# A change to a kernel

A Trainium2 kernel in raw Bass. Each change is traced through the code before it is run; then its result is given, and at the end why.

## The inputs

The reference program's inputs, by name, type and shape:

~~~text
L0_attn_x: float32 [2, 1024, 128]
L0_attn_W_q: float32 [128, 128]
L0_attn_W_k: float32 [128, 128]
L0_attn_W_v: float32 [128, 128]
L0_attn_W_o: float32 [128, 128]
L0_ffn_ln_gamma: float32 [128]
L0_ffn_ln_beta: float32 [128]
L0_ffn_fc1_q: int32 [128, 512]
L0_ffn_fc1_scales: float32 [1, 512]
L0_ffn_fc1_bias: float32 [512]
L0_ffn_fc2_q: int32 [512, 128]
L0_ffn_fc2_scales: float32 [4, 128]
L0_ffn_fc2_bias: float32 [128]
L1_attn_ln_gamma: float32 [128]
L1_attn_ln_beta: float32 [128]
L1_attn_Wq: float32 [128, 128]
L1_attn_bq: float32 [128]
L1_attn_Wk: float32 [128, 128]
L1_attn_bk: float32 [128]
L1_attn_Wv: float32 [128, 128]
L1_attn_bv: float32 [128]
L1_attn_Wo: float32 [128, 128]
L1_attn_bo: float32 [128]
L1_attn_mu: float32 [1, 1, 1, 1]
L1_ffn_w_gate: int32 [384, 128]
L1_ffn_w_up: int32 [384, 128]
L1_ffn_w_down: int32 [128, 384]
L2_attn_norm1_g: float32 [128]
L2_attn_norm1_b: float32 [128]
L2_attn_qkv_w: float32 [384, 128]
L2_attn_proj_w: float32 [128, 128]
L2_attn_proj_b: float32 [128]
L2_attn_norm2_g: float32 [128]
L2_attn_norm2_b: float32 [128]
L2_attn_fc1_w: float32 [512, 128]
L2_attn_fc1_b: float32 [512]
L2_attn_fc2_w: float32 [128, 512]
L2_attn_fc2_b: float32 [128]
L2_ffn_gate_w: float32 [16, 128]
L2_ffn_gate_bias: float32 [16]
L2_ffn_gate_proj: float32 [16, 176, 128]
L2_ffn_up_proj: float32 [16, 176, 128]
L2_ffn_down_proj: float32 [16, 128, 176]
L2_ffn_shared_gate_w: float32 [352, 128]
L2_ffn_shared_up_w: float32 [352, 128]
L2_ffn_shared_down_w: float32 [128, 352]
L3_attn_Wq: float32 [128, 128]
L3_attn_bq: float32 [128]
L3_attn_Wk: float32 [128, 128]
L3_attn_bk: float32 [128]
L3_attn_Wv: float32 [128, 128]
L3_attn_bv: float32 [128]
L3_attn_Wo: float32 [128, 128]
L3_attn_bo: float32 [128]
L3_ffn_Wr: float32 [128, 8]
L3_ffn_br: float32 [8]
L3_ffn_W1: float32 [8, 128, 512]
L3_ffn_b1: float32 [8, 512]
L3_ffn_W2: float32 [8, 512, 128]
L3_ffn_b2: float32 [8, 128]
~~~

## The kernel

This version passes the check below. Parts that the changes do not touch are left out, as marked.

~~~python
import concourse.bass as bass
from concourse import mybir
from contextlib import ExitStack
F32 = mybir.dt.float32
BF16 = mybir.dt.bfloat16
F32R = mybir.dt.float32r
I32 = mybir.dt.int32
ALU = mybir.AluOpType
ACT = mybir.ActivationFunctionType
AX = mybir.AxisListType
P = 128
D = 128
B = 2
S = 1024
TOK = B * S
NT = TOK // P
CH = 512
NC = TOK // CH
TPC = CH // P
H = 16
HD = D // H
HG = 4
NG = B * H // HG
KT = S // P
QH = S // CH
VC = 16
# ... lines 27 to 32 stand in the diff
BF16_ONE = 0x3F80
SCORE_SCALE = float(HD) ** -0.5
EPS = 1e-5
EPS2 = {1: 1e-5, 2: 1e-6}
# ... lines 37 to 39 left out
NARENA = 32768
# ... lines 41 to 50 left out
def sandwich(nc, x, w, cols, rows, rope, fc1q, fc2q, s2row, l1int, l2fc, r2w, r2b, moe2, moe2sel,
             r3w, r3b, moe3a, moe3b, consts, out):
    ctx = ExitStack()
    with ctx:
        def sb(name, shape, dt=F32):
            return ctx.enter_context(nc.sbuf_tensor(name, shape, dt))
        def sem(name):
            return ctx.enter_context(nc.semaphore(name))
        X = sb("X", [P, TOK])
        XH = sb("XH", [P, TOK])
        XN = sb("XN", [P, TOK])
        with nc.sbuf_tensor("SHARED", [P, NARENA + TOK], F32) as shared:
            pass
        ROUNDED = [(a, b, sb(f"ROUNDED{a}", [P, b - a], F32R)) for a, b in zip(PIECES, PIECES[1:])]
        ARENA, hT = shared[:, 0:NARENA], shared[:, NARENA:NARENA + TOK]
        QS = [sb(f"QS{i}", [P, 2, S], BF16) for i in range(2)]
# ... lines 67 to 76 stand in the diff
        C = sb("C", [P, NCOLS])
# ... lines 78 to 85 stand in the diff
        SDY, SDX, SDK = sb("SDY", [P, NT]), sb("SDX", [P, NT]), sb("SDK", [P, NT])
        RSY, RSX, RSK = sb("RSY", [P, NT]), sb("RSX", [P, NT]), sb("RSK", [P, NT])
        NBY, NBX = sb("NBY", [P, NT]), sb("NBX", [P, NT])
        ZERO = sb("ZERO", [P, 32])
        EPSC = sb("EPSC", [P, 3])
        PS = ctx.enter_context(nc.psum_tensor("PS", [P, 8 * CH], F32))
        def bank(i, a=0, b=CH):
            return PS[:, i * CH + a:i * CH + b]
# ... lines 94 to 108 left out
        def rounded(at, n):
            a, b, piece = [x for x in ROUNDED if x[0] <= at < x[1]][0]
            assert at + n <= b
            return piece[:, at - a:at - a + n]
        hR = rounded(NARENA, TOK)
        PB = [arena(2048 * i, 2048).rearrange("p (h q) -> p h q", h=HG) for i in range(3)]
# ... lines 115 to 126 stand in the diff
        rope_in = sem("rope_in")
        cbase = sem("cbase")
        v_own = sem("v_own")
        p_own = sem("p_own")
# ... lines 131 to 141 left out
        class Own:
            def __init__(self, eng, s):
                self.eng, self.s, self.n = eng, s, 0
# ... lines 145 to 152 left out
        class Edge:
            def __init__(self, y=None, y0=0, y_at=4, add=None, inner=False, turn=True, eps2=None,
                         keep=False, scale=1.0, bias=None, split=False):
                self.y, self.y0, self.y_at, self.add, self.inner = y, y0, y_at, add, inner
                self.turn, self.eps2, self.keep, self.scale, self.bias = turn, eps2, keep, scale, bias
                self.split = split
                self.norm_y = y is not None and not inner
                self.n_y, self.n_x = n_edge
                n_edge[0] += NC * self.norm_y
                n_edge[1] += NC * turn
# ... lines 163 to 176 left out
        def dve_edge(dve, own, e):
            def y_stats(c):
# ... lines 179 to 182 left out
                src = (lambda t: tile(XH, t)) if e.add is not None else (lambda t: tile(Yp, t))
                dve_stats(dve, own, STY, MVY, src, c).then_inc(y_var, 1)
# ... lines 185 to 220 left out
        def act_edge(act, e):
# ... lines 222 to 229 left out
            def y_roots(c):
                act.wait_ge(y_var, e.n_y + c + 1)
                root(SDY, MVY, c, EPSC[:, 0:1]).then_inc(y_root, 1)
            def y_apply(c):
                act.wait_ge(y_scale, e.n_y + c + 1)
                apply(Yp if e.add is None else XH, RSY, NBY, c).then_inc(y_norm, 1)
# ... lines 236 to 278 left out
                then(NC - 1)
        A = {}
        BASE = 1
        def sems(L, names):
# ... lines 283 to 289 stand in the diff
            if isinstance(g, int):
                return v[g, hh]
            return v[bass.ds(g, 1), hh].rearrange("g r p n -> (g r) p n")
        def gcols(buf, g, a, b):
            if isinstance(g, int):
                return buf[:, g * 256 + a:g * 256 + b]
            return buf[:, bass.ds(g * 256 + a, b - a)]
        def group_place(g, qh):
            v = AT[:, :].rearrange("p (b a i g e) -> p b a g i e", b=B, a=QH, i=TPC, g=HG)
            if isinstance(g, int):
                w = v[:, g // HG, qh, g % HG]
            else:
                w = v[:, bass.ds(g // HG, 1), qh, bass.ds(g % HG, 1)].rearrange("p b g i e -> p (b g i) e")
            return w.rearrange("p i (h d) -> p i h d", h=HG)
# ... lines 304 to 314 left out
        def act_values(act, L):
            dst = Vall[:, :].rearrange("p (b g k e) -> p b g k e", b=B, g=HG, k=KT)
            for c in range(NC):
                act.wait_ge(A[L, "vt"], c + 1)
                k0 = (c % QH) * TPC
                act.activation(dst[:, c // QH, :, k0:k0 + TPC, :],
                               bank(4 + c).rearrange("p (k g e) -> p g k e", k=TPC, g=HG), ACT.Copy)\
                   .then_inc(A[L, "vall"], 1)
        def pool_group_values(pool, L, g, par):
            pool.tensor_copy(Vg[par][:, :, :, 0:HD],
                             gcols(Vall, g, 0, 256).rearrange("p (k h d) -> p k h d", k=KT, h=HG))\
                .then_inc(A[L, "vg"], 1)
        def pe_project(pe, L, mats):
            for c in range(NC):
                if c == 1:
                    pe.wait_ge(A[L, "vall"], NC)
# ... lines 331 to 335 left out
                ins.then_inc(A[L, "proj"], 1)
        def dve_rope(dve, L):
            for i in range(2 * NC):
                c, m = divmod(i, 2)
                pos = slice((c % QH) * CH, (c % QH) * CH + CH)
                dve.wait_ge(A[L, "proj"], c + 1)
# ... lines 342 to 344 left out
                dve.tensor_tensor(TB, bank(4 * (c % 2) + 2 * m + 1), SIN[:, pos], ALU.mult)\
                   .then_inc(A[L, "rope"], 1)
                dve.wait_ge(A[L, "rope"], i + 1)
                if i >= 2:
                    dve.wait_ge(A[L, "part2"], i - 1)
                dve.tensor_tensor(QF[m], TA, TB, ALU.add).then_inc(A[L, "qf"], 1)
        def act_split_one(act, L, i):
# ... lines 352 to 354 left out
            act.activation(dst[:, 0], QF[m], ACT.Copy).then_inc(A[L, "part0"], 1)
            act.wait_ge(A[L, "res"], i + 1)
            act.activation(dst[:, 1], QF[m], ACT.Copy).then_inc(A[L, "part1"], 1)
# ... lines 358 to 360 left out
        def act_bias_split(act, L):
            for i in range(2 * NC):
                c, m = divmod(i, 2)
                act.wait_ge(A[L, "proj"], c + 1)
                if i >= 2:
                    act.wait_ge(A[L, "part2"], i - 1)
# ... lines 367 to 369 left out
        def split(eng, L):
            for i in range(2 * NC):
                c, m = divmod(i, 2)
                dst = PARTS[:, m, :, c * CH:(c + 1) * CH]
                eng.wait_ge(A[L, "part0"], i + 1)
                eng.tensor_tensor(QF[m], QF[m], dst[:, 0], ALU.subtract).then_inc(A[L, "res"], 1)
                eng.wait_ge(A[L, "res"], i + 1)
                eng.wait_ge(A[L, "part1"], i + 1)
                eng.tensor_tensor(dst[:, 2], QF[m], dst[:, 1], ALU.subtract)\
                   .then_inc(A[L, "part2"], 1)
        def sp_stack(sp, L, b):
            sp.wait_ge(A[L, "part2"], 2 * QH * (b + 1))
            for m, (dst, parts) in enumerate(((qx, Q_PART), (kx, K_PART))):
                for t, part in enumerate(parts):
                    sp.dma_start(dst[b * H:(b + 1) * H, t * HD:(t + 1) * HD, :],
                                 PARTS[:, m, part, b * S:(b + 1) * S]).then_inc(A[L, "q_wr"], 16)
            sp.wait_ge(A[L, "q_wr"], 16 * 2 * TERMS * (b + 1))
        def sp_stacks(sp, L):
            sp_stack(sp, L, 0)
            sp_load_group(sp, L, 0, 0)
            sp_stack(sp, L, 1)
            sp.wait_ge(A[L, "pads1"], 4)
        def sp_load_group(sp, L, g, par):
            for hh in range(2):
                keys = KZ[par].rearrange("r (p x) n -> r x p n", x=2)[:, hh]
                for dst, rows, src in ((QS[par], ROWS + SHIFT, qx), (keys, ROWS, kx)):
                    sp.dma_start(dst[64 * hh:64 * hh + rows, :, :], group_rows(src, g, hh))\
                      .then_inc(A[L, f"ld{par}"], 16)
        LD = 64
        def pool_key_pads(pool, keys, ready):
            keys = keys.rearrange("r (p x) n -> r x p n", x=2)
            for hh in range(2):
                other = 64 - 64 * hh
                pool.memset(keys[other:other + 64, hh], 0.0).then_inc(ready, 1)
                pool.wait_ge(ready, 2 * hh + 1)
                pool.memset(keys[64 * hh + 32:64 * hh + 64, hh], 1.0).then_inc(ready, 1)
                pool.wait_ge(ready, 2 * hh + 2)
        def act_out(act, L, g, qh, pv):
            act.wait_ge(A[L, "pv"], pv)
            act.wait_ge(A[L, "ot"], BASE + QH * g + qh)
            act.activation(OS[:, :], bank(6), ACT.Copy).then_inc(A[L, "o_sb"], 1)
        def pe_out(pe, L, g, qh):
            pe.wait_ge(A[L, "o_sb"], BASE + QH * g + qh + 1)
            pe.wait_ge(A[L, "ot_free"], BASE + QH * g + qh)
            for i in range(TPC):
                ins = pe.transpose(bank(7, i * P, i * P + P), OS[:, i * P:i * P + P], ident[:, :])
            ins.then_inc(A[L, "ot"], 1)
        def dve_out(dve, own, L, g, qh):
# ... lines 418 to 430 stand in the diff
                    ins.then_inc(A[L, "aT"], 1)
            for t in range(NT):
                if t % TPC == 0:
                    pe.wait_ge(A[L, "aTs"], t // TPC + 1)
                pe_y(pe, t, [(tile(hT, t), W[:, WM[out_w], :])], bias)
        def pe_y(pe, t, pairs, bias, at=4 * CH, ready=None):
# ... lines 437 to 441 left out
            if t % TPC == TPC - 1:
                ins.then_inc(ready or y_ready, 1)
        def act_attention_end(act, L):
            for c in range(NC):
                act.wait_ge(A[L, "aT"], c + 1)
# ... lines 447 to 595 stand in the diff
                step(2 * i + 1, 1, i, True)
            step(NG - 2, 0, NG // 2 - 1, True)
            step(NG - 1, 1, NG // 2 - 1, False)
        NW2 = QH * KT
        NUP = 2 * KT
        NU2 = 4 * NUP
        RING = 8
        LAG = 4
        PV2, MUL2 = KT, RING
# ... lines 605 to 608 left out
        def pe_pair(pe, g, par, qh, second, j):
            kt, p = divmod(j, 2)
            v = unit_no(qh, second, j)
            at = (v % 3) * 2 * CH
# ... lines 613 to 618 left out
        def pe_weighted2(pe, g, par, qh, kt):
            pe.wait_ge(A[1, "mul"], MUL2 + 2 * (NW2 * g + KT * qh + kt) + 2)
            if kt == 0:
                pe.wait_ge(A[1, "o_sb"], BASE + QH * g + qh)
                pe.wait_ge(A[1, "vg"], g + 1)
# ... lines 624 to 626 left out
            ins.then_inc(A[1, "pv"], 1)
        def pe_first_pass(pe, g, par, qh, last=None):
# ... lines 629 to 641 left out
        def pe_gated(pe, g, par, i, more):
# ... lines 643 to 645 left out
            if more:
                pe.wait_ge(A[1, f"ld{1 - par}"], LD * (i + 1 + par))
# ... lines 648 to 652 left out
        def unit_weights(j):
            kt, p = divmod(j, 2)
            return EX[:, kt, 2 * p:2 * p + 2, :].rearrange("p h q -> p (h q)")
        def act_factor(act, dst, v, exp):
            src = PS[:, (v % 3) * 2 * CH:(v % 3) * 2 * CH + 2 * CH]
# ... lines 658 to 689 left out
                dve.tensor_copy(OS[:, :], bank(6)).then_inc(A[1, "o_sb"], 1)
# ... lines 691 to 766 left out
        def act_ffn(act, n, hid, func, scale, bias):
            for c in range(NC):
                if c >= 2:
                    act.wait_ge(y_ready, YB[n] + c - 1)
                for m in range(4):
                    act.wait_ge(A[n, "f_mm"], 4 * c + m + 1)
                    act.activation(hid[c % 2][:, m, :], bank(m), func, bias=bias(m),
                                   scale=scale(m) if scale else 1.0).then_inc(A[n, "f_act"], 1)
# ... lines 775 to 779 left out
        for nm in ("w", "mm", "sg", "mul"):
# ... lines 781 to 938 left out
        def dve_top_k(dve, own, vals, e, k, sel, best, tmp):
# ... lines 940 to 948 left out
            src, dst, n = a, b, 1
            while n < e:
                dve.tensor_copy(dst[:, :, 0:n], src[:, :, 0:n])
                own.link(dve.tensor_tensor(dst[:, :, n:e], src[:, :, n:e], src[:, :, 0:e - n], ALU.add))
                src, dst = dst, (c if dst is b else b)
# ... lines 954 to 1035 left out
        for nm in ("htl", "w", "w_own", "gm", "um", "sg", "t", "p", "hi", "h", "dm", "ot"):
# ... lines 1037 to 1044 left out
        for nm in ("htl", "w", "w_own"):
# ... lines 1046 to 1130 left out
        for nm in ("hm", "ge", "hi", "lo", "w2", "wr", "ye", "ca", "cb", "cc", "acc"):
# ... lines 1132 to 1173 left out
        def pe_moe7(pe):
# ... lines 1175 to 1177 left out
            def second(c, m):
# ... lines 1179 to 1182 left out
                at = slice(m * D, m * D + D)
                pe_parts(pe, bank(4 + e % 2), (M3BH[:, at], M3BL[:, at]), (HG7[m % 4], HL7[m % 4]),
                         k == 0, k == 3).then_inc(A[7, "w2"], 1)
            with pe.Fori(0, NC) as c:
                x = (chunk(hR, c), chunk(HTL[7], c))
                for m in range(STEPS7):
# ... lines 1189 to 1192 left out
                    if m < M7:
                        at = slice(m * P, m * P + P)
# ... lines 1195 to 1203 left out
        def act_moe7(act):
            with act.Fori(0, NC) as c:
                for m in range(STEPS7):
# ... lines 1207 to 1211 left out
                    if 1 <= m < M7 + 1:
# ... lines 1213 to 1215 left out
                        act.activation(HG7[n % 4], GE7[n % 4], ACT.Copy).then_inc(A[7, "hi"], 1)
                    e = (m - 7) // 4
                    if m % 4 == 3 and 0 <= e < E3:
                        act.wait_ge(A[7, "w2"], BASE + M7 * c + 4 * e + 4)
# ... lines 1220 to 1222 left out
        def dve_moe7(dve):
            def station(c, e, k):
                n = E3 * c + e
                if k == 0:
                    dve.wait_ge(A[7, "ye"], BASE + n + 1)
                    dve.wait_ge(A[7, "cb"], BASE + n)
                    dve.tensor_scalar(CA7, YE7[e % 2], 0.0, None, ALU.max).then_inc(A[7, "ca"], 1)
                elif k == 1:
                    dve.wait_ge(A[7, "ca"], n + 1)
                    dve.wait_ge(A[7, "cc"], BASE + n)
                    dve.scalar_tensor_tensor(out=CB7, in0=YE7[e % 2], scalar=0.0, in1=CA7,
                                             op0=ALU.min, op1=ALU.add).then_inc(A[7, "cb"], 1)
                elif k == 2:
                    dve.wait_ge(A[7, "cb"], BASE + n + 1)
                    dve.wait_ge(A[7, "wr"], n + 1)
                    dve.wait_ge(A[7, "acc"], BASE + n)
                    dst = chunk(ACC7, c) if e == 0 else CC7
                    dve.tensor_tensor(dst, CB7, bank(6 + e % 2), ALU.mult).then_inc(A[7, "cc"], 1)
                else:
                    dve.wait_ge(A[7, "cc"], BASE + n + 1)
# ... lines 1243 to 1247 left out
            with dve.Fori(0, NC) as c:
                for m in range(STEPS7):
                    if m < M7:
                        dve.wait_ge(A[7, "hi"], M7 * c + m + 1)
                        dve.wait_ge(A[7, "w2"], BASE + M7 * c + (m - 3 if m >= 4 else 0))
                        dve.tensor_tensor(HL7[m % 4], GE7[m % 4], HG7[m % 4].bitcast(F32), ALU.subtract)\
                           .then_inc(A[7, "lo"], 1)
# ... lines 1255 to 1276 left out
        def _(sp):
            xv = x.rearrange("b (k p) d -> p (b k) d", p=P)
            Xv = X[:, :].rearrange("p (t d) -> p t d", d=D)
            for c in range(NC):
                k = slice(c * TPC, c * TPC + TPC)
                sp.dma_start(Xv[:, k], xv[:, k]).then_inc(x_in[c], 16)
# ... lines 1283 to 1301 stand in the diff
                    sp.wait_ge(A[1, "pv"], NW2 * g + PV2)
                    sp_load_group(sp, 1, g + 1, 1 - par)
            over_groups(sp, load_next)
            sp_late(sp)
# ... lines 1306 to 1312 left out
        def _(pool):
            pool.memset(ident[:, :], 0.0).then_inc(p_own, 1)
            pool.memset(identb[:, :], 0.0).then_inc(p_own, 1)
            pool.memset(ones1[:, :], 1.0).then_inc(cbase, 1)
            pool.wait_ge(p_own, 2)
            for m in (ident, identb):
                pool.affine_select(out=m[:, :], in_=m[:, :], compare_op=ALU.not_equal, fill=1.0,
                                   base=0, pattern=[[-1, P]], channel_multiplier=1).then_inc(cbase, 1)
            for par in range(2):
                pool.memset(Vg[par][:, :, :, HD:VC], 0.0).then_inc(p_own, 1)
                pool.wait_ge(p_own, 3 + par)
# ... lines 1324 to 1348 stand in the diff
            late(pool, 3)
            pool_split_weights(pool, 7, ((M3A, M3AH, M3AL), (M3B, M3BH, M3BL)))
            pool_rest_of_h(pool, 7)
        @block.tensor
        def _(pe):
# ... lines 1354 to 1370 stand in the diff
            pe_ffn(pe, 1, turned(1), FW1, FW2, HID0, RW["fc2b"])
            pe_edge(pe, edges[2])
            pe_values(pe, 1, turned(2), RW["bv1"])
            pe_project(pe, 1, ("q1", "k1"))
            pe.wait_ge(A[1, "qf"], 2 * NC)
            pe.wait_ge(A[1, "ld0"], LD)
# ... lines 1377 to 1393 left out
            pe_linear_plain(pe, 6, WM["o3"], RW["bo3"])
            pe_edge(pe, edges[7], pe_logits(pe, 7, R3W, E3))
            pe_turn_weights(pe, 7, CWB7, 3 * E3)
            pe_moe7(pe)
# ... lines 1398 to 1408 stand in the diff
            act_edge(act, edges[2])
            act_values(act, 1)
            act_bias_split(act, 1)
            act_first_pass(act, 0, 0)
            over_groups(act, lambda g, par, i, more: act_gated(act, g, more))
# ... lines 1414 to 1432 left out
            act_turn_weights(act, 7, 3 * E3)
            act_moe7(act)
            act_edge(act, edges["end"])
# ... lines 1436 to 1458 stand in the diff
            split(dve, 1)
            dve.memset(R4[:, 0, 0:1], 0.0).then_inc(A[1, "pv"], PV2)
            dve.memset(R4[:, 0, 1:2], 0.0).then_inc(A[1, "mul"], MUL2)
            dve.memset(R4[:, 0, 2:3], 0.0).then_inc(A[1, "s_act"], 1)
            over_groups(dve, lambda g, par, i, more: dve_gated(dve, own, g))
            dve_edge(dve, own, edges[3])
            dve.wait_ge(late_in[0], 16 * N_LATE[0])
            dve.tensor_scalar(LF, LI, 1.0 / 127.0, None, ALU.mult).then_inc(A[3, "w"], 1)
# ... lines 1467 to 1485 left out
def layout(inputs):
# ... lines 1487 to 1489 left out
    T = lambda a: a.T
# ... lines 1491 to 1508 left out
    rows = np.concatenate([f["L0_ffn_fc2_bias"], f["L1_attn_bv"], f["L1_attn_bo"], f["L2_attn_proj_b"],
                           f["L2_attn_fc2_b"], f["L3_attn_bk"], f["L3_attn_bv"], f["L3_attn_bo"]])[None]
    assert rows.shape == (1, NROWS)
    inv = np.float32(10000.0) ** (np.float32(-2.0) * np.arange(HD // 2, dtype=np.float32) / np.float32(HD))
    ang = np.arange(S, dtype=np.float32)[:, None] * inv[None, :]
    d = np.arange(D) % HD
# ... lines 1515 to 1523 stand in the diff
    s2row = np.broadcast_to(f["L0_ffn_fc2_scales"].reshape(1, -1), (P, F3))
    l1int = np.concatenate([T(f["L1_ffn_w_gate"]), T(f["L1_ffn_w_up"]), tiles(T(f["L1_ffn_w_down"]))], 1)
    l2fc = np.concatenate([T(f["L2_attn_fc1_w"]), tiles(T(f["L2_attn_fc2_w"]))], 1)
    r2w = np.concatenate([T(f["L2_ffn_gate_w"]), np.broadcast_to(f["L2_ffn_gate_bias"][None], (P, E2)),
                          f["L3_ffn_Wr"], np.broadcast_to(f["L3_ffn_br"][None], (P, E3))], 1)
# ... lines 1529 to 1570 left out
~~~

## The check

Each version is built for the chip and then run in the instruction-level simulator with its race detector on. The run must end, and the outputs must be finite and agree with the reference within bounds. A version can fail by a data race, a semaphore race, a deadlock, NaN or inf, wrong values, a read of memory that it has not written, or a refusal by the build. The simulator fills memory that was never written with NaN and refuses most reads of bytes that still belong to an earlier tile.

## Change 1, to the kernel above

~~~diff
--- before.py
+++ after.py
@@ -27,6 +27,7 @@
 TERMS = 6
 ROWS = TERMS * HD
 SHIFT = 3
+SHIFT0 = 2
 Q_PART = (0, 0, 0, 1, 1, 2)
 K_PART = (0, 1, 2, 0, 1, 0)
 BF16_BIG = 0xF180
@@ -67,10 +68,10 @@
         KZ = [sb("KZ0", [P, HG, S], BF16)[:, :, :], hT[:, :].bitcast(BF16).rearrange("p (h n) -> p h n", h=HG)]
         Vg = [sb(f"Vg{i}", [P, KT, HG, VC]) for i in range(2)]
         OS = sb("OS", [P, CH])
-        NM = [sb(f"NM{i}", [P, HG * KT]) for i in range(2)]
-        NR = sb("NR", [P, HG * KT])
-        NB = [sb(f"NB{i}", [P, SHIFT, HG * KT], BF16) for i in range(2)]
-        MT = sb("MT", [SHIFT * HG * KT, P], BF16)
+        NM = [sb(f"NM{i}", [P, HG, KT]) for i in range(2)]
+        NMH = [sb(f"NMH{i}", [P, HG, KT - TPC]) for i in range(2)]
+        NB = [sb(f"NB{i}", [P, SHIFT0, HG * KT], BF16) for i in range(2)]
+        MT = sb("MT", [SHIFT0 * HG * KT, P], BF16)
         R4 = sb("R4", [P, TPC, HG])
         NMU = sb("NMU", [P, 1])
         W = sb("W", [P, NW, D])
@@ -78,8 +79,7 @@
         RWS = sb("RWS", [1, NROWS])
         ident = sb("ident", [P, P])
         identb = sb("identb", [P, P], BF16)
-        maskA = sb("maskA", [P, P], BF16)
-        maskB = sb("maskB", [P, P], BF16)
+        masks = sb("masks", [P, 2 * 2 * P + P // 2], BF16)
         ones1 = sb("ones1", [1, P])
         STY, STX = sb("STY", [P, NT * 6]), sb("STX", [P, NT * 6])
         MVY, MVX = sb("MVY", [P, NT, 2]), sb("MVX", [P, NT, 2])
@@ -115,12 +115,17 @@
         COS = arena(6144, S)
         SIN = arena(6144 + S, S)
         PARTS = ARENA[:, 24576:24576 + 6144].bitcast(BF16).rearrange("p (m t n) -> p m t n", m=2, t=3)
+        Q0 = [ARENA[:, 8192 + S * i:8192 + S * i + S].bitcast(BF16).rearrange("p (a n) -> p a n", a=2)
+              for i in range(3)]
+        K0 = [ARENA[:, 8192 + S * i:8192 + S * i + S].bitcast(BF16).rearrange("p (a n) -> p a n", a=2)
+              for i in range(3, 6)]
+        K0_ALL = ARENA[:, 8192 + 3 * S:8192 + 6 * S].bitcast(BF16)
         TA = arena(14336, CH)
         TB = arena(14336 + CH, CH)
         QF = [arena(30720, CH), arena(30720 + CH, CH)]
         qx = nc.dram_tensor("qx", (B * H, ROWS + SHIFT, S), BF16, kind="Internal").ap()
         kx = nc.dram_tensor("kx", (B * H, ROWS, S), BF16, kind="Internal").ap()
-        mx = nc.dram_tensor("mx", (2, SHIFT * HG * KT, P), BF16, kind="Internal").ap()
+        mx = nc.dram_tensor("mx", (2, SHIFT0 * HG * KT, P), BF16, kind="Internal").ap()
         x_in = [sem(f"x_in{c}") for c in range(NC)]
         w_in = sem("w_in")
         c_in = sem("c_in")
@@ -283,7 +288,7 @@
             for nm in names.split():
                 A[L, nm] = sem(f"L{L}_{nm}")
         COMMON = "proj qf rope pads1 part0 res part1 part2 vt vall q_wr ld0 ld1 vg o_sb ot ot_free aT aTs "
-        sems(0, COMMON + "a_mm a_red b_mm b_exp pv nm nmt mt m_wr m_ld0 m_ld1")
+        sems(0, COMMON + "ones ld2 a_mm a_red a_min b_mm b_exp pv nm mt m_wr m_ld0 m_ld1 m_ld2")
         sems(1, COMMON + "s_mm s_act mul pv")
         def group_rows(t, g, hh):
             v = t.rearrange("(g p x) r n -> g x r p n", p=2, x=2)
@@ -418,13 +423,15 @@
             dve.wait_ge(A[L, "ot"], BASE + QH * g + qh + 1)
             v = bank(7).rearrange("p (i h e) -> p i h e", i=TPC, h=HG)
             dve.reciprocal(R4[:, :, :], v[:, :, :, HD]).then_inc(A[L, "rope"], 1)
-            rope0 = 2 * NC if L == 0 else 0
-            dve.wait_ge(A[L, "rope"], rope0 + QH * g + qh + 1)
+            dve.wait_ge(A[L, "rope"], QH * g + qh + 1)
             dve.tensor_tensor(group_place(g, qh),
                               v[:, :, :, 0:HD], R4[:, :, :].unsqueeze(3).broadcast_to([P, TPC, HG, HD]),
                               ALU.mult).then_inc(A[L, "ot_free"], 1)
         def pe_attention_end(pe, L, out_w, bias):
-            pe.wait_ge(A[L, "ot_free"], BASE + QH * NG)
+            if L == 0:
+                pe.wait_ge(A[0, "a_red"], NG * (NMAX + 1 + QH))
+            else:
+                pe.wait_ge(A[L, "ot_free"], BASE + QH * NG)
             for t in range(NT):
                 ins = pe.transpose(PS[:, t * D:(t + 1) * D], tile(AT, t), ident[:, :])
                 if t % TPC == TPC - 1:
@@ -447,149 +454,257 @@
                 act.activation(chunk(hT, c), bank(c), ACT.Copy).then_inc(A[L, "aTs"], 1)
         STEPS = [(0, kt) for kt in range(TPC)] + [(1, kt) for kt in (0, 4, 5, 6, 7, 1, 2, 3)]
         NSTEP = len(STEPS)
-        NU = HG * KT
-        EXP0, PV0 = 1, 2
-        UNITS = [0, 4, 4, 4, 4, 4, 4, 4, 4, 0, 0, 0]
-        UNIT0 = [sum(UNITS[:s]) for s in range(NSTEP + 1)]
-        TURN_MAX = 10
-        TURN0 = 6
+        HALF = (TPC, NSTEP)
+        MAXES = [(0, 0), (1, 0), (2, 0), (3, 0), (4, 0), (4, 1), (5, 0), (5, 1), (6, 0), (6, 1), (7, 0), (7, 1)]
+        NMAX = 2 * len(MAXES)
+        LEAD = 10
+        RING0 = (4, 5, 7)
+        MASKQ = [masks[:, P * i:P * i + P] for i in range(2)]
+        MASKK = [masks[:, 2 * P + P * i:2 * P + P * i + P] for i in range(2)]
+        EYE64 = masks[:, 4 * P:4 * P + P // 2]
+        def max_cols(j):
+            qt, hi = MAXES[j]
+            return (qt + 1) * P - CH if hi else min(CH, (qt + 1) * P)
+        def step_cols(s):
+            qh, kt = STEPS[s]
+            return max(0, kt * P - qh * CH)
+        class Slots:
+            def __init__(self):
+                self.n = 0
+            def take(self):
+                self.n += 1
+                return self.n - 1
+        def slot(k, x):
+            return (k % 2) * 2 * CH + x * CH
+        def pe_slot_free(pe, k):
+            if k >= 2:
+                pe.wait_ge(A[0, "a_red"], k - 1)
+        def pe_max(pe, slots, m):
+            g, u = divmod(m, NMAX)
+            if g >= NG:
+                return
+            if u == 0:
+                pe.wait_ge(A[0, f"ld{g % 3}"], LD * (g // 3 + 1))
+            p, j = divmod(u, len(MAXES))
+            qt, hi = MAXES[j]
+            n = max_cols(j)
+            diag = qt // TPC == hi
+            q, key = Q0[g % 3], K0[g % 3]
+            k = slots.take()
+            pe_slot_free(pe, k)
+            for x in range(2):
+                r = slice(64 * x, 64 * x + ROWS)
+                ins = pe.matmul(PS[:, slot(k, x):slot(k, x) + n], q[r, p, qt * P:qt * P + P],
+                                key[r, p, hi * CH:hi * CH + n], start=True, stop=not diag)
+            for half in range(2 if diag else 0):
+                at = n - P + half * 64
+                for x in range(2):
+                    r = slice(64 * x, 64 * x + 64)
+                    ins = pe.matmul(PS[:, slot(k, x) + at:slot(k, x) + at + 64], MASKQ[half][r, :], EYE64[r, :],
+                                    start=False, stop=half == 1)
+            ins.then_inc(A[0, "a_mm"], 1)
+        def dve_max(dve, slots, m):
+            g, u = divmod(m, NMAX)
+            if g >= NG:
+                return
+            p, j = divmod(u, len(MAXES))
+            qt, hi = MAXES[j]
+            k = slots.take()
+            dve.wait_ge(A[0, "a_mm"], k + 1)
+            dst = NMH[g % 2][:, 2 * p:2 * p + 2, qt - TPC:qt - TPC + 1] if hi else NM[g % 2][:, 2 * p:2 * p + 2, qt:qt + 1]
+            src = PS[:, slot(k, 0):slot(k, 0) + 2 * CH].rearrange("p (x n) -> p x n", x=2)[:, :, 0:max_cols(j)]
+            dve.tensor_reduce(out=dst, in_=src, axis=AX.X, op=ALU.max, negate=True).then_inc(A[0, "a_red"], 1)
+            if u == NMAX - 1:
+                dve_max_parts(dve, g, k)
+        def dve_max_parts(dve, g, k):
+            nm, nb = NM[g % 2], NB[g % 2]
+            flat = nm[:, :, :].rearrange("p h k -> p (h k)")
+            dve.wait_ge(A[0, "a_red"], k + 1)
+            dve.tensor_tensor(nm[:, :, TPC:KT], nm[:, :, TPC:KT], NMH[g % 2][:, :, :], ALU.min)\
+               .then_inc(A[0, "a_min"], 1)
+            dve.wait_ge(A[0, "a_min"], g + 1)
+            dve.tensor_copy(nb[:, 0], flat).then_inc(A[0, "nm"], 1)
+            dve.wait_ge(A[0, "nm"], 2 * g + 1)
+            dve.tensor_tensor(nb[:, 1], flat, nb[:, 0], ALU.subtract).then_inc(A[0, "nm"], 1)
+        NROW = SHIFT0 * HG * KT
+        def pe_max_turn(pe, slots, g):
+            k = slots.take()
+            pe_slot_free(pe, k)
+            pe.wait_ge(A[0, "nm"], 2 * g + 2)
+            pe.transpose(PS[:, slot(k, 0):slot(k, 0) + CH].bitcast(BF16)[0:NROW, 0:P],
+                         NB[g % 2][:, :, :].rearrange("p t n -> p (t n)"), identb[:, :]).then_inc(A[0, "a_mm"], 1)
+        def dve_max_rows(dve, slots, g):
+            k = slots.take()
+            dve.wait_ge(A[0, "a_mm"], k + 1)
+            if g:
+                dve.wait_ge(A[0, "m_wr"], 16 * g)
+            dve.tensor_copy(MT[:, :], PS[:, slot(k, 0):slot(k, 0) + CH].bitcast(BF16)[0:NROW, 0:P])\
+               .then_inc(A[0, "mt"], 1)
+            dve.wait_ge(A[0, "mt"], g + 1)
+            dve.memset(ZERO[:, 30:31], 0.0).then_inc(A[0, "a_red"], 1)
+        def sp_max_rows(sp, g):
+            sp.wait_ge(A[0, "mt"], g + 1)
+            sp.dma_start(mx[g % 2], MT[:, :]).then_inc(A[0, "m_wr"], 16)
+            sp.wait_ge(A[0, "m_wr"], 16 * g + 16)
+            v = mx[g % 2].rearrange("(t p x k) q -> x t p (k q)", t=SHIFT0, p=2, x=2)
+            for x in range(2):
+                sp.dma_start(Q0[g % 3][64 * x + ROWS:64 * x + ROWS + SHIFT0, :, :], v[x])\
+                  .then_inc(A[0, f"m_ld{g % 3}"], 16)
+        def pe_scores(pe, g, s, p):
+            qh, kt = STEPS[s]
+            q0 = step_cols(s)
+            diag = kt // TPC == qh
+            for x in range(2):
+                n = HG * (NSTEP * g + s) + 2 * p + x
+                at = RING0[n % 3]
+                r = slice(64 * x, 64 * x + ROWS + SHIFT0)
+                if n >= 3:
+                    pe.wait_ge(A[0, "b_exp"], n - 2)
+                ins = pe.matmul(bank(at, q0), K0[g % 3][r, p, kt * P:kt * P + P],
+                                Q0[g % 3][r, p, qh * CH + q0:qh * CH + CH], start=True, stop=not diag)
+                r = slice(64 * x, 64 * x + 64)
+                for half in range(2 if diag else 0):
+                    ins = pe.matmul(bank(at, q0 + 64 * half, q0 + 64 * half + 64), MASKK[half][r, :], EYE64[r, :],
+                                    start=False, stop=half == 1)
+                ins.then_inc(A[0, "b_mm"], 1)
+        def act_weights(act, g, s):
+            q0 = step_cols(s)
+            t = NSTEP * g + s
+            if t >= 3:
+                act.wait_ge(A[0, "pv"], t - 2)
+            for h in range(HG):
+                n = HG * t + h
+                act.wait_ge(A[0, "b_mm"], n + 1)
+                act.activation(PB[t % 3][:, h, q0:CH], bank(RING0[n % 3], q0), ACT.Exp, scale=SCORE_SCALE)\
+                   .then_inc(A[0, "b_exp"], 1)
+        def pe_weighted(pe, t, part):
+            g, s = divmod(t, NSTEP)
+            qh, kt = STEPS[s]
+            q0 = step_cols(s)
+            cut = q0 + (CH - q0) // 2 if kt and CH - q0 > 2 * P else CH
+            a, b = ((q0, cut), (cut, CH))[part]
+            if part == 0:
+                pe.wait_ge(A[0, "b_exp"], HG * (t + 1))
+                if kt == 0:
+                    if g or qh:
+                        pe.wait_ge(A[0, "o_sb"], QH * g + qh)
+                    pe.wait_ge(A[0, "vg"], g + 1)
+            if a == b:
+                return
+            last = s + 1 in HALF
+            for h in range(HG):
+                ins = pe.matmul(PS[32 * h:32 * h + VC, 6 * CH + a:6 * CH + b], Vg[g % 2][:, kt, h, :],
+                                PB[t % 3][:, h, a:b], start=kt == 0, stop=last and b == CH)
+            if b == CH:
+                ins.then_inc(A[0, "pv"], 1)
+        def act_out0(act, n):
+            g, qh = divmod(n, QH)
+            act.wait_ge(A[0, "pv"], NSTEP * g + HALF[qh])
+            if n:
+                act.wait_ge(A[0, "ot"], n)
+            act.activation(OS[:, :], bank(6), ACT.Copy).then_inc(A[0, "o_sb"], 1)
+        def pe_out0(pe, slots, n):
+            k = slots.take()
+            pe_slot_free(pe, k)
+            pe.wait_ge(A[0, "o_sb"], n + 1)
+            for i in range(TPC):
+                ins = pe.transpose(PS[:, slot(k, 0) + i * P:slot(k, 0) + i * P + P], OS[:, i * P:i * P + P],
+                                   ident[:, :])
+            ins.then_inc(A[0, "ot"], 1)
+        def dve_out0(dve, slots, n):
+            k = slots.take()
+            dve.wait_ge(A[0, "ot"], n + 1)
+            v = PS[:, slot(k, 0):slot(k, 0) + CH].rearrange("p (i h e) -> p i h e", i=TPC, h=HG)
+            dve.reciprocal(R4[:, :, :], v[:, :, :, HD]).then_inc(A[0, "rope"], 1)
+            dve.wait_ge(A[0, "rope"], 2 * NC + n + 1)
+            dve.tensor_tensor(group_place(n // QH, n % QH), v[:, :, :, 0:HD],
+                              R4[:, :, :].unsqueeze(3).broadcast_to([P, TPC, HG, HD]), ALU.mult)\
+               .then_inc(A[0, "a_red"], 1)
+        def turn_due(m):
+            g, u = divmod(m, NMAX)
+            return g - 1 if u == 1 and 1 <= g <= NG else None
+        def out_due(g, s):
+            if s == 6:
+                return QH * g
+            return QH * g - 1 if s == 2 and g else None
+        def pe_attend0(pe):
+            slots = Slots()
+            def unit(m):
+                pe_max(pe, slots, m)
+                if turn_due(m) is not None:
+                    pe_max_turn(pe, slots, turn_due(m))
+            for m in range(NMAX + LEAD):
+                unit(m)
+            for g in range(NG):
+                for s in range(NSTEP):
+                    t = NSTEP * g + s
+                    m = NMAX * (g + 1) + LEAD + 2 * s
+                    unit(m)
+                    if s == 0:
+                        pe.wait_ge(A[0, f"m_ld{g % 3}"], 32 * (g // 3 + 1))
+                    pe_scores(pe, g, s, 0)
+                    if t:
+                        pe_weighted(pe, t - 1, 0)
+                    unit(m + 1)
+                    pe_scores(pe, g, s, 1)
+                    if t:
+                        pe_weighted(pe, t - 1, 1)
+                    if out_due(g, s) is not None:
+                        pe_out0(pe, slots, out_due(g, s))
+            pe_weighted(pe, NSTEP * NG - 1, 0)
+            pe_weighted(pe, NSTEP * NG - 1, 1)
+            pe_out0(pe, slots, QH * NG - 1)
+        def dve_attend0(dve):
+            slots = Slots()
+            def unit(m):
+                dve_max(dve, slots, m)
+                if turn_due(m) is not None:
+                    dve_max_rows(dve, slots, turn_due(m))
+            for m in range(NMAX + LEAD):
+                unit(m)
+            for g in range(NG):
+                for s in range(NSTEP):
+                    m = NMAX * (g + 1) + LEAD + 2 * s
+                    unit(m)
+                    unit(m + 1)
+                    if out_due(g, s) is not None:
+                        dve_out0(dve, slots, out_due(g, s))
+            dve_out0(dve, slots, QH * NG - 1)
+        def act_attend0(act):
+            for g in range(NG):
+                for s in range(NSTEP):
+                    act_weights(act, g, s)
+                    if s == 0 and g:
+                        act_out0(act, QH * g - 1)
+                    if s == TPC:
+                        act_out0(act, QH * g)
+            act_out0(act, QH * NG - 1)
+        def sp_load0(sp, g):
+            if g >= 3:
+                sp.wait_ge(A[0, "b_mm"], HG * NSTEP * (g - 2))
+            for x in range(2):
+                for dst, src in ((Q0[g % 3], qx), (K0[g % 3], kx)):
+                    sp.dma_start(dst[64 * x:64 * x + ROWS, :, :], group_rows(src, g, x)[0:ROWS])\
+                      .then_inc(A[0, f"ld{g % 3}"], 16)
+        def sp_attend0(sp):
+            sp_stack(sp, 0, 0)
+            sp.wait_ge(A[0, "ones"], 1)
+            for g in range(3):
+                sp_load0(sp, g)
+            sp_stack(sp, 0, 1)
+            sp_max_rows(sp, 0)
+            for g in range(NG):
+                if g + 1 < NG:
+                    sp_max_rows(sp, g + 1)
+                if g + 3 < NG:
+                    sp_load0(sp, g + 3)
+        def pool_attend0(pool):
+            for g in range(NG):
+                if g:
+                    pool.wait_ge(A[0, "pv"], NSTEP * (g - 1))
+                pool_group_values(pool, 0, g, g % 2)
         def operands(par, h):
             return QS[par][:, h // 2, :], KZ[par][:, h, :]
-        def pe_max_unit(pe, g, par, u):
-            h, qt = divmod(u, KT)
-            q, k = operands(par, h)
-            at = (u % 2) * 2 * CH
-            n = (qt + 1) * P
-            if not (isinstance(g, int) and g == 0 and u < 2):
-                pe.wait_ge(A[0, "a_red"], NU * g + u - 1)
-            for lo in range(0, n, CH):
-                hi = min(n, lo + CH)
-                diag = lo <= qt * P < hi
-                ins = pe.matmul(PS[:, at + lo:at + hi], q[:, qt * P:qt * P + P], k[:, lo:hi],
-                                start=True, stop=not diag)
-                if diag:
-                    ins = pe.matmul(PS[:, at + qt * P:at + qt * P + P], identb[:, :], maskA[:, :],
-                                    start=False, stop=True)
-            ins.then_inc(A[0, "a_mm"], 1)
-        def dve_max_unit(dve, g, par, u):
-            h, qt = divmod(u, KT)
-            at = (u % 2) * 2 * CH
-            dve.wait_ge(A[0, "a_mm"], NU * g + u + 1)
-            dve.tensor_reduce(out=NM[par][:, u:u + 1], in_=PS[:, at:at + (qt + 1) * P], axis=AX.X,
-                              op=ALU.max, negate=True).then_inc(A[0, "a_red"], 1)
-        def dve_max_parts(dve, g, par):
-            dve.wait_ge(A[0, "a_red"], NU * g + NU)
-            dve.tensor_copy(NB[par][:, 0], NM[par][:, :]).then_inc(A[0, "nm"], 1)
-            dve.wait_ge(A[0, "nm"], 4 * g + 1)
-            dve.tensor_tensor(NR[:, :], NM[par][:, :], NB[par][:, 0], ALU.subtract).then_inc(A[0, "nm"], 1)
-            dve.wait_ge(A[0, "nm"], 4 * g + 2)
-            dve.tensor_copy(NB[par][:, 1], NR[:, :]).then_inc(A[0, "nm"], 1)
-            dve.wait_ge(A[0, "nm"], 4 * g + 3)
-            dve.tensor_tensor(NB[par][:, 2], NR[:, :], NB[par][:, 1], ALU.subtract).then_inc(A[0, "nm"], 1)
-        NROW = SHIFT * NU
-        def pe_max_turn(pe, g, par, outs):
-            pe.wait_ge(A[0, "nm"], 4 * g + 4)
-            if outs is not None:
-                pe.wait_ge(A[0, "ot_free"], BASE + outs)
-            pe.transpose(bank(7).bitcast(BF16)[0:NROW, 0:P], NB[par][:, :, :].rearrange("p t n -> p (t n)"),
-                         identb[:, :]).then_inc(A[0, "nmt"], 1)
-        def act_max_rows(act, g):
-            act.wait_ge(A[0, "nmt"], g + 1)
-            act.wait_ge(A[0, "m_wr"], BASE + 16 * g)
-            act.activation(MT[:, :], bank(7).bitcast(BF16)[0:NROW, 0:P], ACT.Copy)\
-               .then_inc(A[0, "mt"], 1)
-        def sp_max_rows(sp, g, par):
-            sp.wait_ge(A[0, "mt"], g + 1)
-            sp.dma_start(mx[par], MT[:, :]).then_inc(A[0, "m_wr"], 16)
-            sp.wait_ge(A[0, "m_wr"], BASE + 16 * g + 16)
-            v = mx[par].rearrange("(t p x k) q -> x t p (k q)", t=SHIFT, p=2, x=2)
-            for hh in range(2):
-                sp.dma_start(QS[par][64 * hh + ROWS:64 * hh + ROWS + SHIFT, :, :], v[hh])\
-                  .then_inc(A[0, f"m_ld{par}"], 16)
-        def pe_scores(pe, g, par, s, heads):
-            qh, kt = STEPS[s]
-            q0 = max(0, kt * P - qh * CH)
-            for h in heads:
-                q, k = operands(par, h)
-                pe.wait_ge(A[0, "b_exp"], HG * NSTEP * g + HG * s + h - 1 + EXP0)
-                diag = kt // TPC == qh
-                ins = pe.matmul(bank(4 + h % 2, q0), k[:, kt * P:kt * P + P],
-                                q[:, qh * CH + q0:qh * CH + CH], start=True, stop=not diag)
-                if diag:
-                    ins = pe.matmul(bank(4 + h % 2, q0, q0 + P), identb[:, :], maskB[:, :],
-                                    start=False, stop=True)
-                ins.then_inc(A[0, "b_mm"], 1)
-        def act_weights(act, g, s):
-            qh, kt = STEPS[s]
-            q0 = max(0, kt * P - qh * CH)
-            act.wait_ge(A[0, "pv"], NSTEP * g + s - 2 + PV0)
-            for h in range(HG):
-                act.wait_ge(A[0, "b_mm"], BASE + HG * NSTEP * g + HG * s + h + 1)
-                act.activation(PB[s % 3][:, h, q0:CH], bank(4 + h % 2, q0), ACT.Exp, scale=SCORE_SCALE)\
-                   .then_inc(A[0, "b_exp"], 1)
-        def pe_weighted(pe, g, par, s):
-            qh, kt = STEPS[s]
-            q0 = max(0, kt * P - qh * CH)
-            pe.wait_ge(A[0, "b_exp"], HG * (NSTEP * g + s + 1) + EXP0)
-            if kt == 0:
-                pe.wait_ge(A[0, "o_sb"], BASE + QH * g + qh)
-                pe.wait_ge(A[0, "vg"], g + 1)
-            last = s + 1 in HALF
-            for h in range(HG):
-                ins = pe.matmul(PS[32 * h:32 * h + VC, 6 * CH + q0:7 * CH], Vg[par][:, kt, h, :],
-                                PB[s % 3][:, h, q0:CH], start=kt == 0, stop=last)
-            ins.then_inc(A[0, "pv"], 1)
-        HALF = [TPC, NSTEP]
-        def pe_causal(pe, g, par, i, more):
-            pe.wait_ge(A[0, f"m_ld{par}"], 32 * (i + 1))
-            for s in range(NSTEP):
-                units = list(range(UNIT0[s], UNIT0[s + 1])) if more else []
-                if units and units[0] == 0:
-                    pe.wait_ge(A[0, f"ld{1 - par}"], LD * (i + 1 + par))
-                def unit():
-                    if units:
-                        pe_max_unit(pe, g + 1, 1 - par, units.pop(0))
-                if more and s == TURN_MAX:
-                    pe_max_turn(pe, g + 1, 1 - par, QH * g + 1)
-                pe_scores(pe, g, par, s, (0, 1))
-                if s == TURN0:
-                    pe_out(pe, 0, g, 0)
-                unit()
-                if s:
-                    pe_weighted(pe, g, par, s - 1)
-                unit()
-                pe_scores(pe, g, par, s, (2, 3))
-                while units:
-                    unit()
-            pe_weighted(pe, g, par, NSTEP - 1)
-            if more:
-                pe.wait_ge(A[0, "mt"], g + 2)
-            pe_out(pe, 0, g, 1)
-        def dve_causal(dve, own, g, par, more):
-            for s in range(NSTEP):
-                if s == TURN0:
-                    dve_out(dve, own, 0, g, 0)
-                if more:
-                    for u in range(UNIT0[s], UNIT0[s + 1]):
-                        dve_max_unit(dve, g + 1, 1 - par, u)
-            if more:
-                dve_max_parts(dve, g + 1, 1 - par)
-            dve_out(dve, own, 0, g, 1)
-        def act_causal(act, g, more):
-            for s in range(NSTEP):
-                act_weights(act, g, s)
-                if s == TPC:
-                    act_out(act, 0, g, 0, NSTEP * g + HALF[0] + PV0)
-                if more and s == TURN_MAX - 1:
-                    act_max_rows(act, g + 1)
-            act_out(act, 0, g, 1, NSTEP * g + HALF[1] + PV0)
-        def sp_causal(sp, g, par):
-            sp.wait_ge(A[0, "b_mm"], BASE + HG * NSTEP * g)
-            sp_load_group(sp, 0, g + 1, 1 - par)
-            sp_max_rows(sp, g + 1, 1 - par)
-        def pool_causal(pool, g, par):
-            pool.wait_ge(A[0, "pv"], NSTEP * g + PV0)
-            pool_group_values(pool, 0, g + 1, 1 - par)
         def over_groups(eng, step):
             with eng.Fori(0, NG // 2 - 1) as i:
                 step(2 * i, 0, i, True)
@@ -1283,19 +1398,16 @@
             sp.dma_start(W[:, :, :], w).then_inc(w_in, 16)
             sp.dma_start(C[:, :], cols).then_inc(c_in, 16)
             sp.dma_start(RWS[:, :], rows).then_inc(c_in, 16)
-            sp.dma_start(maskA[:, :], consts[0].bitcast(BF16)).then_inc(c_in, 16)
-            sp.dma_start(maskB[:, :], consts[1].bitcast(BF16)).then_inc(c_in, 16)
+            sp.dma_start(masks[:, :], consts.bitcast(BF16)).then_inc(c_in, 16)
             sp.dma_start(COS, rope[0]).then_inc(rope_in, 16)
             sp.dma_start(SIN, rope[1]).then_inc(rope_in, 16)
             for dst, src in ((FQ1, fc1q), (FQ2, fc2q), (FS2, s2row)):
                 sp.dma_start(dst, src).then_inc(f0_in, 16)
+            sp_attend0(sp)
             sp.wait_ge(pads, 8)
             for i in range(SHIFT):
                 sp.dma_start(qx[:, ROWS + i, :], QS[1][32:64, 0, :]).then_inc(zeros_wr, 16)
             sp.wait_ge(zeros_wr, 16 * SHIFT)
-            sp_stacks(sp, 0)
-            sp_max_rows(sp, 0, 0)
-            over_groups(sp, lambda g, par, i, more: sp_causal(sp, g, par) if more else None)
             sp_stacks(sp, 1)
             def load_next(g, par, i, more):
                 if more:
@@ -1324,25 +1436,24 @@
                 ins = pool.memset(Vg[par][:, :, :, HD:HD + 1], 1.0)
             ins.then_inc(p_own, 1)
             pool.wait_ge(p_own, 5)
+            split(pool, 0)
+            pool.wait_ge(A[0, "vall"], NC)
+            pool_attend0(pool)
             pool_key_pads(pool, KZ[0], pads)
             for par in range(2):
                 for hh in range(2):
                     pool.memset(QS[par][64 * hh + 32:64 * hh + 64, :, :], 0.0).then_inc(pads, 1)
                     pool.wait_ge(pads, 5 + 2 * par + hh)
-            for L in (0, 1):
-                if L == 0:
-                    split(pool, L)
-                pool.wait_ge(A[L, "part2"], 2 * NC)
-                pool.wait_ge(A[L, "proj"], NC)
-                pool_key_pads(pool, KZ[1], A[L, "pads1"])
-                pool.wait_ge(A[L, "vall"], NC)
-                pool_group_values(pool, L, 0, 0)
-                def values_next(g, par, i, more, L=L):
-                    if more:
-                        n = NSTEP * g + PV0 if L == 0 else NW2 * g + PV2
-                        pool.wait_ge(A[L, "pv"], n)
-                        pool_group_values(pool, L, g + 1, 1 - par)
-                over_groups(pool, values_next)
+            pool.wait_ge(A[1, "part2"], 2 * NC)
+            pool.wait_ge(A[1, "proj"], NC)
+            pool_key_pads(pool, KZ[1], A[1, "pads1"])
+            pool.wait_ge(A[1, "vall"], NC)
+            pool_group_values(pool, 1, 0, 0)
+            def values_next(g, par, i, more):
+                if more:
+                    pool.wait_ge(A[1, "pv"], NW2 * g + PV2)
+                    pool_group_values(pool, 1, g + 1, 1 - par)
+            over_groups(pool, values_next)
             late(pool, 2)
             pool_split_weights(pool, 5, ((MG, MGH, MGL), (MU, MUH, MUL), (MD, MDH, MDL)))
             pool_rest_of_h(pool, 5)
@@ -1354,17 +1465,12 @@
             pe.wait_ge(cbase, NBASE)
             pe_edge(pe, edges[0])
             pe.wait_ge(w_in, 16)
-            pe.wait_ge(c_in, 64)
+            pe.wait_ge(c_in, 48)
             pe.wait_ge(v_own, 1)
             pe_values(pe, 0, turned(0), None)
             pe_project(pe, 0, ("q0", "qs0", "k0", "ks0"))
             pe.wait_ge(A[0, "qf"], 2 * NC)
-            pe.wait_ge(A[0, "ld0"], LD)
-            for u in range(NU):
-                pe_max_unit(pe, 0, 0, u)
-            pe_max_turn(pe, 0, 0, None)
-            pe.wait_ge(A[0, "mt"], 1)
-            over_groups(pe, lambda g, par, i, more: pe_causal(pe, g, par, i, more))
+            pe_attend0(pe)
             pe_attention_end(pe, 0, "o0", None)
             pe_edge(pe, edges[1])
             pe.wait_ge(A[1, "f_w"], 1)
@@ -1398,11 +1504,10 @@
         @block.scalar
         def _(act):
             act_edge(act, edges[0])
-            act.wait_ge(c_in, 64)
+            act.wait_ge(c_in, 48)
             act_values(act, 0)
             act_split(act, 0)
-            act_max_rows(act, 0)
-            over_groups(act, lambda g, par, i, more: act_causal(act, g, more))
+            act_attend0(act)
             act_attention_end(act, 0)
             act_edge(act, edges[1])
             act_ffn(act, 1, HID0, ACT.Silu, lambda m: col("s1", m), lambda m: col("fb1", m))
@@ -1436,23 +1541,21 @@
         @block.vector
         def _(dve):
             own = Own(dve, v_own)
-            for i, key in enumerate([(L, nm) for L in (0, 1) for nm in ("o_sb", "ot", "ot_free")] + [(0, "m_wr"), (0, "b_mm")] + \
+            for i, key in enumerate([(L, nm) for L in (1,) for nm in ("o_sb", "ot", "ot_free")] + \
                     [(5, nm) for nm in ("sg", "t", "p", "h", "dm", "ot")] + \
                     [(7, nm) for nm in ("ge", "w2", "ye", "cb", "cc", "acc")]):
                 dve.memset(ZERO[:, i:i + 1], 0.0).then_inc(A[key], BASE)
-            dve.memset(EPSC[:, 0:1], EPS).then_inc(A[0, "pv"], PV0)
-            dve.memset(EPSC[:, 1:2], EPS * EPS2[1]).then_inc(A[0, "b_exp"], EXP0)
+            dve.memset(K0_ALL, 1.0).then_inc(A[0, "ones"], 1)
+            dve.memset(EPSC[:, 0:1], EPS)
+            dve.memset(EPSC[:, 1:2], EPS * EPS2[1])
             dve.memset(EPSC[:, 2:3], EPS * EPS2[2]).then_inc(A[7, "lo"], BASE7)
             own.link(dve.memset(bank(6), 0.0))
             dve_edge(dve, own, edges[0])
-            dve.wait_ge(c_in, 64)
+            dve.wait_ge(c_in, 48)
             own.link(dve.tensor_scalar(NMU[:, :], col("mu"), -1.0, None, ALU.mult))
             dve.wait_ge(rope_in, 32)
             dve_rope(dve, 0)
-            for u in range(NU):
-                dve_max_unit(dve, 0, 0, u)
-            dve_max_parts(dve, 0, 0)
-            over_groups(dve, lambda g, par, i, more: dve_causal(dve, own, g, par, more))
+            dve_attend0(dve)
             dve_dequant0(dve)
             dve_edge(dve, own, edges[1])
             dve_edge(dve, own, edges[2])
@@ -1515,9 +1618,10 @@
     cos = np.cos(ang).astype(np.float32).T[d // 2]
     sin = np.sin(ang).astype(np.float32).T[d // 2] * np.where(d % 2 == 0, -1.0, 1.0)[:, None].astype(np.float32)
     rope = np.stack([cos, sin]).astype(np.float32)
-    k, q = np.meshgrid(np.arange(P), np.arange(P))
-    mA = np.where(k > q, BF16_BIG, 0).astype(np.uint16)
-    consts = np.stack([mA, mA.T])
+    r, i = np.arange(P)[:, None] % 64, np.arange(P)[None]
+    consts = np.concatenate([np.where(i < r, BF16_BIG, 0), np.where(i < 64 + r, BF16_BIG, 0),
+                             np.where(i > r, BF16_BIG, 0), np.where(i > 64 + r, BF16_BIG, 0),
+                             np.where(i[:, 0:64] == r, BF16_ONE, 0)], 1).astype(np.uint16)
     tiles = lambda a: a.reshape(-1, P, a.shape[-1]).transpose(1, 0, 2).reshape(P, -1)
     fc1q = f["L0_ffn_fc1_q"]
     fc2q = tiles(f["L0_ffn_fc2_q"])
~~~

### Trace

1. The diff, hunk by hunk.
 - `SHIFT0 = 2`: two shift rows for layer 0 instead of three.
 - `NM`, `NB`, `MT` are reshaped, `NMH` is added and `NR` goes; `masks` [128, 576] replaces `maskA`/`maskB`.
 - `Q0`, `K0`, `K0_ALL` occupy ARENA 8192..14336; `mx` shrinks to 64 rows per half.
 - Semaphores: `ones ld2 a_min m_ld2` are added, `nmt` goes.
 - `dve_out` serves layer 1 only; `pe_attention_end` waits on `a_red` for layer 0.
 - Layer 0 attention is unrolled: slot pairs in banks 0-1 and 2-3, scores in banks 4, 5, 7, PV in bank 6.
 - Engine programs: `c_in` waits become 48, layer 0 preloads go, pads and zero rows move after layer 0, and host `consts` changes.

2. Masks. In `pe_max`, out[q, c] = MASKQ[half][c, q], where the key is 64·half + c. The host gives `i < r` and `i < 64 + r`, so it masks key > q. MASKK gives `i > r` and `i > 64 + r` for [key, q], also right. Columns: 4·128 + 64 = 576, matching `consts`. `c_in` now gets three DMAs, 48.

3. Row tiles. Head x uses partitions 64x..64x+48 (or +50, or +64 for masks). The Trainium skill says different row tiles must not write one bank at once. In `pe_max`, x selects bank x of the pair. In `pe_scores`, consecutive n take different entries of `RING0`; n = 3 returns to bank 4 only after `b_exp` >= 1, when n = 0 has been read. Matmuls complete in program order, so one increment on the last is enough.

4. Shift rows. `K0_ALL` is set to 1.0 with `ones`; SP waits for it before `sp_load0`, which rewrites rows 64x..64x+47 only. Rows 48 and 49 stay 1. Q rows 48 and 49 come from `mx`, ordered (t p x k), matching `NB`. PE waits `m_ld` >= 32·(g//3+1). Two bf16 terms change the shift slightly, but numerator and denominator share it. Whether something else sits at 8192..14336 depends on omitted lines.

5. Loads. Each `sp_load0` gives 4·16 = 64 = LD. Load 3 waits `b_mm` >= 48, the end of group 0. `pe_max` needs it at m = 72, which PE reaches at g = 1, s = 7. SP reaches load 3 after `sp_max_rows(1)`, whose turn is m = 49, at g = 0, s = 7. Group 5 needs `b_mm` 144 and is read at m = 120, g = 3, s = 7. No cycle appears. Group 4 starts batch 1, and its load follows `sp_stack(sp, 0, 1)`.

6. Reuse of `mx[g % 2]`: turn g+2 comes at PE group g+1, after PE waited for `m_ld` of group g. `MT` waits `m_wr` >= 16·g. `NB` is reused after the `a_mm` of its transpose. Each is ordered.

7. PV. `act_weights` waits `pv` >= t-2, so `PB[t % 3]` is free. At s = 5, PE starts qh = 1 and waits `o_sb` >= 2g+1; ACT emits that copy after its weights of s = 4, needing `pv` 12g+4, which PE gave at s = 4. For s = 1 of group g, `o_sb` >= 2g comes from `act_out0(2g-1)`, which needs `pv` 12g and `ot` 2g-1. Both exist. The split columns are contiguous, and `kt == 0` covers all 512 in one start. `Vg` waits `pv` >= 12(g-1), the end of group g-2. Before attention PE waits `qf` >= 2·NC, so all banks were read by rope.

8. Slot totals. Each group has 24 maxes, 1 turn and 2 outs, so `a_red` ends at 8·27 = 216, as `pe_attention_end` waits. PE and DVE take slots in the same order. `a_red` >= k-1 frees slot k-2, so the PSUM pair is safe.

9. Layer 1 preparation. `pads` reaches 8 after `pool_attend0`; SP waits for it before writing zero rows 48..50 of `qx`, which layer 0 loads exclude through `[0:ROWS]`. The removed initial counts of `pv`, `b_exp`, `m_wr`, `b_mm`, `o_sb` and `ot` match layer 0 waits without BASE.

10. Removed waits: `R4`. The old `pe_out` waited `ot_free` >= BASE + QH·g + qh, so the multiply that read `R4` for the previous output finished before the next transpose, and hence before the next `reciprocal`. The new `pe_out0` has only `pe_slot_free`. Does that cover `R4`? With other slots between two outs, yes: the previous out is slot k-2 or older. For outs 11 and 12 several slots intervene; between 12 and 13 lies turn 7 (m = 193, g = 6, s = 7), so out 12 is slot k-2.

11. Last group. At g = 7 the units run from m = 202 to 225; `pe_max` returns because g >= NG, and `turn_due` gives nothing (m = 217 has g = 9). Outs 13 (s = 2), 14 (s = 6) and 15 (after the loop) therefore take consecutive slots 213, 214, 215. `pe_out0(15)` waits `a_red` >= 214, which covers out 13 but not out 14's multiply. The same holds for out 14 against out 13.

12. Other closings sought for step 11. `act_out0(15)` waits `pv` and `ot` >= 15, neither of which follows the multiply. DVE waits `ot` >= 16, then writes `R4`; its `rope` wait follows its own reciprocal. So `dve.reciprocal(R4[:, :, :], ...)` of out 15 has no semaphore after the multiply of out 14 that reads `R4`, only program order on VectorE. The kernel elsewhere puts waits on exactly this: `dve.wait_ge(A[7, "cb"], BASE + n)` stands before overwriting `CA7`, read by an earlier VectorE op. The Trainium skill shows that same-engine read-after-write is unsafe without a wait; it does not say the same of write-after-read, so whether the detector objects is not certain.

13. Weighing. Arithmetic, masks, slots, loads and waits for progress come out right. The one unclosed access is the `R4` overwrite in the last group, present on every schedule as an access pair without a semaphore. Its values would be right in practice, so the forecast is a race report, with a pass as the close alternative if VectorE queue order is accepted for write-after-read.

Verdict before the run: it fails with a data race (chance of passing: 48 in 100).

### Result

The version deadlocked.

~~~text
DeadlockException: Deadlock detected!
simulate(): machine quiescent with 68 timeline(s) still parked — deadlock:
  core 0 I-10989: parked on SemWait { wait: SyncWait { sync_type: semaphore, id: 146, ant_name: Some("L0_a_mm"), wait_mode: sem_ge_imm, wait_value: Some(67), wait_reg: None }, receive_overhead_ns: 7 }
  core 0 I-122: parked on SemWait { wait: SyncWait { sync_type: semaphore, id: 153, ant_name: Some("L0_mt"), wait_mode: sem_ge_imm, wait_value: Some(3), wait_reg: None }, receive_overhead_ns: 0 }
  core 0 I-1245: parked on SemWait { wait: SyncWait { sync_type: semaphore, id: 147, ant_name: Some("L0_a_red"), wait_mode: sem_ge_imm, wait_value: Some(67), wait_reg: None }, receive_overhead_ns: 29 }
[cut]
~~~

## Trying a fix

The wait for `a_mm` >= 67 is slot 66 in `dve_max`; the one for `a_red` >= 67 is `pe_slot_free` at slot 68; SP's `mt` >= 3 follows. The other parked lines are cut. `k` counts maxes, turns and outs, but `pe_out0` raises only `ot`, so `k + 1` exceeds the `a_mm` total by one per earlier out. Slot 66 is m = 63: 64 maxes, two turns, out 0. After it `a_mm` is 66. Slot 67 is out 1, which adds nothing; slot 68 needs slot 66 reduced. The change's shared `k` set this off. The waits in `dve_max` and `dve_max_rows` must leave out earlier outs; `a_red` rightly counts every slot. Counting on VectorE leaves PE's increments alone. The open `R4` overwrite of step 11 gets a wait for `a_red` >= `k`.

~~~diff
--- before.py
+++ after.py
@@ -472,4 +472,5 @@
             def __init__(self):
                 self.n = 0
+                self.outs = 0
             def take(self):
                 self.n += 1
@@ -511,5 +512,5 @@
             qt, hi = MAXES[j]
             k = slots.take()
-            dve.wait_ge(A[0, "a_mm"], k + 1)
+            dve.wait_ge(A[0, "a_mm"], k + 1 - slots.outs)
             dst = NMH[g % 2][:, 2 * p:2 * p + 2, qt - TPC:qt - TPC + 1] if hi else NM[g % 2][:, 2 * p:2 * p + 2, qt:qt + 1]
             src = PS[:, slot(k, 0):slot(k, 0) + 2 * CH].rearrange("p (x n) -> p x n", x=2)[:, :, 0:max_cols(j)]
@@ -536,5 +537,5 @@
         def dve_max_rows(dve, slots, g):
             k = slots.take()
-            dve.wait_ge(A[0, "a_mm"], k + 1)
+            dve.wait_ge(A[0, "a_mm"], k + 1 - slots.outs)
             if g:
                 dve.wait_ge(A[0, "m_wr"], 16 * g)
@@ -614,4 +615,6 @@
         def dve_out0(dve, slots, n):
             k = slots.take()
+            slots.outs += 1
+            dve.wait_ge(A[0, "a_red"], k)
             dve.wait_ge(A[0, "ot"], n + 1)
             v = PS[:, slot(k, 0):slot(k, 0) + CH].rearrange("p (i h e) -> p i h e", i=TPC, h=HG)
~~~

Each max and turn on VectorE now waits for exactly its own `a_mm` increment, so slot 66 waits for 66 and frees slot 68. The total is 8·25 = 200 increments, with the final `a_red` still 216. The added `a_red` wait counts only earlier VectorE increments, so it cannot block. The remaining risk is a fault the deadlock hid, likely an overlap at ARENA 8192..14336 with a left-out placement, or a race in later groups. A pass is more likely than not. Chance of passing: 72 in 100.

The patched version failed with a data race.

~~~text
RaceCondition: Serialization hazard (Pool instruction with Q7 core 4 writing SBUF partitions 64-79 then Pool instruction with Q7 core 0 writing SBUF partitions 64-79): the earlier instruction is Pool instruction #38 and engine Pool is only synchronized with Pool instructions through #36 when the current instruction issues; two Q7 cores both reading, or both writing, the same 16 SBUF partitions at the same time can corrupt data and hang the Pool engine (seen on trn2 hardware). Make the Pool engine wait for the earlier instruction's completion before it issues the current one.
Earlier instruction:
I-377 :  PL TensorCopy wait:S[L0_pv]>=72 out=[dt.float32@Vg1_set:[[512, 128], [16, 32], [1, 8]]] in=[dt.float32@XH_set+1792:[[2048, 128], [1, 256]]]  update:S[L0_vg]++1
Current instruction:
[cut]
~~~

### A second try, on top of the first

The deadlock is gone: `pv` reached 72, and a fault it hid now shows. The copy into `Vg1` waits for `pv` >= 72 = 12·(7 - 1), so it is group 7's, the last of `pool_attend0`. The current instruction is cut, but `pool_key_pads` follows with `other = 64` at `hh` 0 and a memset from partition 64. Cores count from the operand's start, so core 0 writes partitions 64-79 there, which core 4 wrote in the copy. The change moved `pool_key_pads(pool, KZ[0], pads)` behind the copies; before it the wait for `p_own` >= 5 stood directly in front. Pool must wait for `vg` >= `NG`, its own last count. The later pad memsets already wait on `pads`, and `pool_key_pads` for `KZ[1]` follows the wait for `pads` 8.

~~~diff
--- before.py
+++ after.py
@@ -1443,4 +1443,5 @@
             pool.wait_ge(A[0, "vall"], NC)
             pool_attend0(pool)
+            pool.wait_ge(A[0, "vg"], NG)
             pool_key_pads(pool, KZ[0], pads)
             for par in range(2):
~~~

The eight copies of layer 0 each raise `vg` by one, so the wait for `NG` = 8 ends with the last copy and orders every earlier Pool copy before the memset from partition 64. It depends on no other engine, so it brings no cycle, and nothing else raises that semaphore. What remains is a fault still hidden in the last groups or after layer 0, likely in left-out placements; the two added waits do not touch those. Chance of passing: 77 in 100.

The patched version passed the check.

The run confirms the patched version under the check only, since it was not run on a chip. The deadlock went with the new `a_mm` counts, and the Pool report with the wait for `vg`; both are cures. The wait for `a_red` >= `k` ran only together with the counts, so no run shows that it was needed. The pad memsets give up overlapping the last copies. The current instruction of the Pool report is not printed; that it was the first pad memset is read from the code, and the pass with that one wait added agrees. The guesses in both tries at a fault in left-out placements, in the first at ARENA 8192..14336, were not borne out.

## Why change 1 failed

A wait for a count can be met only if increments that do not themselves depend on that wait add up to the count. Where the wait value is a running number, each use that takes a number without raising the awaited semaphore leaves the total one short, unless the value leaves that use out. This follows from the code's own arithmetic. Before the change, `dve_max_unit` waited for `NU * g + u + 1`, which counted maxes alone, and outputs took no number from that count. A chip would hang as well: the Trainium skill on debugging hangs names unsatisfiable semaphore waits as a cause.

The second rule concerns Pool. Program order on Pool does not keep its Q7 cores apart, and the cores are counted from the operand's start partition. Two instructions with different start partitions can thus put two cores on the same 16 partitions. Where both read, or both write, those partitions, that hazard is real on trn2 and needs a wait for completion or an explicit drain between the two.

The trace in hindsight. Step 8 stopped short. It counted slots and `a_red` ("24 maxes, 1 turn and 2 outs") and saw both engines take slots alike, but never checked that `a_mm` kept pace: 25 increments stand against 27 numbers a group. Step 13's claim that waits for progress come out right was therefore false.

Step 13 also called the `R4` overwrite "the one unclosed access". The first pad memset after `pool_attend0`, which was not ordered after the last copy, was another. Step 1 noted that the pads move, and step 9 followed `pads` to 8, but neither compared the start partitions of the last copy and the first memset.

The slot numbers in step 11 (213, 214, 215) recount correctly, but the failing version never reached them. The patched version closes that access with `dve.wait_ge(A[0, "a_red"], k)`, which makes the previous output's multiply finish before the next `reciprocal`.

To carry over. Where one running number serves as the wait value of a shared semaphore, check that every use which takes a number also increments that semaphore, or that the wait value leaves that use out. If neither holds, carry the shortfall past its second occurrence, since a two-deep ring can absorb the first. When Pool work moves, compare its start partitions with those of every earlier Pool instruction whose completion it is not yet made to wait for.
